# First full raw-Bass version of the GNN + GRU + layernorm kernel: five hand-synchronised engine streams, split-float32r matmuls, and a software pipeline over eight batches

A Trainium2 kernel in raw Bass, reviewed for correctness before it was run.

## The reference

~~~python
import numpy as np
import jax
import jax.numpy as jnp
def _softmax(x, axis=-1):
    return jax.nn.softmax(x, axis=axis)
def _gelu(x):
    return jax.nn.gelu(x, approximate=True)
def _silu(x):
    return jax.nn.silu(x)
def _sigmoid(x):
    return jax.nn.sigmoid(x)
def _layernorm(x, axis=-1, eps=1e-05):
    m = jnp.mean(x, axis=axis, keepdims=True)
    v = jnp.var(x, axis=axis, keepdims=True)
    return (x - m) / jnp.sqrt(v + eps)
def _scatter_add(tgt, idx, src, axis=0):
    return tgt.at[idx].add(src)
def _segment_sum(src, seg, n):
    return jax.ops.segment_sum(src, seg, n)
kernel_name = 'mk_adj_resnorm_d1_adj_r2_cbbc6d'
def setup_inputs(seed: int=0):
    np.random.seed(seed)
    _w = jnp.asarray
    def _rec_inputs():
        import jax
        import jax.numpy as jnp
        _gk = jax.random.key(seed)
        x = 7.22e-05 + 1 * jax.random.normal(jax.random.fold_in(_gk, 1), (8, 1024, 128), jnp.float32)
        _a = jax.random.bernoulli(jax.random.fold_in(_gk, 2), 0.015625, (8, 1024, 1024))
        _a = jnp.logical_or(_a, jnp.swapaxes(_a, -1, -2))
        _a = jnp.logical_or(_a, jnp.eye(1024, dtype=bool))
        _af = _a.astype(jnp.float32)
        adj = _af
        return (x, adj)
    x, adj = _rec_inputs()
    def _L0_gnn_setup():
        import jax, jax.numpy as jnp
        import numpy as np
        from jax import lax
        DIM = 128
        EPS = 1e-05
        def _bn(h, g, b, m, v):
            scale = g / jnp.sqrt(v + EPS)
            return h * scale[None, :, None] + (b - m * scale)[None, :, None]
        def _conv1d(h, w, pad):
            return lax.conv_general_dilated(h, w, window_strides=(1,), padding=[(pad, pad)], dimension_numbers=('NCH', 'OIH', 'NCH'))
        key = jax.random.key(seed)
        ks = jax.random.split(key, 16)
        bs, n, d = (16, 1024, DIM)
        s = 0.05
        return {'x': jax.random.normal(ks[0], (bs, n, d), jnp.float32), 'mask': jnp.ones((bs, n, n), jnp.float32), 'w_se': jax.random.normal(ks[1], (3, d), jnp.float32) * s, 'b_se': jnp.zeros((3,), jnp.float32), 'conv1_w': jax.random.normal(ks[2], (d, d, 1), jnp.float32) * s, 'bn1_g': jnp.ones((d,), jnp.float32), 'bn1_b': jnp.zeros((d,), jnp.float32), 'bn1_m': jnp.zeros((d,), jnp.float32), 'bn1_v': jnp.ones((d,), jnp.float32), 'conv2_w': jax.random.normal(ks[3], (d, d, 17), jnp.float32) * s, 'bn2_g': jnp.ones((d,), jnp.float32), 'bn2_b': jnp.zeros((d,), jnp.float32), 'bn2_m': jnp.zeros((d,), jnp.float32), 'bn2_v': jnp.ones((d,), jnp.float32), 'w_msg': jax.random.normal(ks[4], (d, d), jnp.float32) * s, 'b_msg': jnp.zeros((d,), jnp.float32), 'w_ih': jax.random.normal(ks[5], (3 * d, 2 * d), jnp.float32) * s, 'b_ih': jnp.zeros((3 * d,), jnp.float32), 'w_hh': jax.random.normal(ks[6], (3 * d, d), jnp.float32) * s, 'b_hh': jnp.zeros((3 * d,), jnp.float32)}
    _L0_gnn_all = _L0_gnn_setup()
    _L0_gnn_in = {k: v for k, v in _L0_gnn_all.items() if k in ('w_se', 'b_se', 'conv1_w', 'bn1_g', 'bn1_b', 'bn1_m', 'bn1_v', 'conv2_w', 'bn2_g', 'bn2_b', 'bn2_m', 'bn2_v', 'w_msg', 'b_msg', 'w_ih', 'b_ih', 'w_hh', 'b_hh')}
    del _L0_gnn_all
    return {'x': x, 'adj': adj, 'L0_gnn_w_se': _L0_gnn_in['w_se'], 'L0_gnn_b_se': _L0_gnn_in['b_se'], 'L0_gnn_conv1_w': _L0_gnn_in['conv1_w'], 'L0_gnn_bn1_g': _L0_gnn_in['bn1_g'], 'L0_gnn_bn1_b': _L0_gnn_in['bn1_b'], 'L0_gnn_bn1_m': _L0_gnn_in['bn1_m'], 'L0_gnn_bn1_v': _L0_gnn_in['bn1_v'], 'L0_gnn_conv2_w': _L0_gnn_in['conv2_w'], 'L0_gnn_bn2_g': _L0_gnn_in['bn2_g'], 'L0_gnn_bn2_b': _L0_gnn_in['bn2_b'], 'L0_gnn_bn2_m': _L0_gnn_in['bn2_m'], 'L0_gnn_bn2_v': _L0_gnn_in['bn2_v'], 'L0_gnn_w_msg': _L0_gnn_in['w_msg'], 'L0_gnn_b_msg': _L0_gnn_in['b_msg'], 'L0_gnn_w_ih': _L0_gnn_in['w_ih'], 'L0_gnn_b_ih': _L0_gnn_in['b_ih'], 'L0_gnn_w_hh': _L0_gnn_in['w_hh'], 'L0_gnn_b_hh': _L0_gnn_in['b_hh']}
def reference(x, adj, L0_gnn_w_se, L0_gnn_b_se, L0_gnn_conv1_w, L0_gnn_bn1_g, L0_gnn_bn1_b, L0_gnn_bn1_m, L0_gnn_bn1_v, L0_gnn_conv2_w, L0_gnn_bn2_g, L0_gnn_bn2_b, L0_gnn_bn2_m, L0_gnn_bn2_v, L0_gnn_w_msg, L0_gnn_b_msg, L0_gnn_w_ih, L0_gnn_b_ih, L0_gnn_w_hh, L0_gnn_b_hh):
    import jax
    import jax.numpy as jnp
    def _L0_gnn_ref(x, mask, w_se, b_se, conv1_w, bn1_g, bn1_b, bn1_m, bn1_v, conv2_w, bn2_g, bn2_b, bn2_m, bn2_v, w_msg, b_msg, w_ih, b_ih, w_hh, b_hh):
        import jax, jax.numpy as jnp
        import numpy as np
        from jax import lax
        DIM = 128
        EPS = 1e-05
        def _bn(h, g, b, m, v):
            scale = g / jnp.sqrt(v + EPS)
            return h * scale[None, :, None] + (b - m * scale)[None, :, None]
        def _conv1d(h, w, pad):
            return lax.conv_general_dilated(h, w, window_strides=(1,), padding=[(pad, pad)], dimension_numbers=('NCH', 'OIH', 'NCH'))
        d = x.shape[-1]
        xc = jnp.transpose(x, (0, 2, 1))
        h = _bn(_conv1d(xc, conv1_w, 0), bn1_g, bn1_b, bn1_m, bn1_v)
        h = jax.nn.relu(h)
        h = _bn(_conv1d(h, conv2_w, 8), bn2_g, bn2_b, bn2_m, bn2_v)
        x_conv = jnp.transpose(jax.nn.relu(h + xc), (0, 2, 1))
        s = x @ w_se.T + b_se
        sq = jnp.sum(s * s, axis=-1)
        dist = sq[:, :, None] + sq[:, None, :] - 2.0 * jnp.einsum('bnd,bmd->bnm', s, s)
        A = jnp.exp(-dist) * mask
        msg = jax.nn.relu(x @ w_msg.T + b_msg)
        x_nmp = jnp.einsum('bnm,bmd->bnd', A, msg)
        x_in = jnp.concatenate([x_conv, x_nmp], axis=-1)
        gi = x_in @ w_ih.T + b_ih
        gh = x @ w_hh.T + b_hh
        gi_r, gi_z, gi_n = (gi[..., :d], gi[..., d:2 * d], gi[..., 2 * d:])
        gh_r, gh_z, gh_n = (gh[..., :d], gh[..., d:2 * d], gh[..., 2 * d:])
        r = jax.nn.sigmoid(gi_r + gh_r)
        z = jax.nn.sigmoid(gi_z + gh_z)
        nn_ = jnp.tanh(gi_n + r * gh_n)
        return (1.0 - z) * nn_ + z * x
    x = _layernorm(x + _L0_gnn_ref(x, adj, L0_gnn_w_se, L0_gnn_b_se, L0_gnn_conv1_w, L0_gnn_bn1_g, L0_gnn_bn1_b, L0_gnn_bn1_m, L0_gnn_bn1_v, L0_gnn_conv2_w, L0_gnn_bn2_g, L0_gnn_bn2_b, L0_gnn_bn2_m, L0_gnn_bn2_v, L0_gnn_w_msg, L0_gnn_b_msg, L0_gnn_w_ih, L0_gnn_b_ih, L0_gnn_w_hh, L0_gnn_b_hh), axis=-1)
    return x
_drawn_inputs = setup_inputs
def setup_inputs(seed=0):
    import zlib
    import numpy as np
    out = dict(_drawn_inputs(seed))
    spreads = {'L0_gnn_b_se': (0.0, 0.8),
     'L0_gnn_bn1_g': (1.0, 0.6),
     'L0_gnn_bn1_b': (0.0, 0.56),
     'L0_gnn_bn1_m': (0.0, 0.496),
     'L0_gnn_bn1_v': (1.0, 0.6),
     'L0_gnn_bn2_g': (1.0, 0.6),
     'L0_gnn_bn2_b': (0.0, 0.8),
     'L0_gnn_bn2_m': (0.0, 0.794),
     'L0_gnn_bn2_v': (1.0, 0.6),
     'L0_gnn_b_msg': (0.0, 0.1),
     'L0_gnn_b_ih': (0.0, 0.312),
     'L0_gnn_b_hh': (0.0, 0.424)}
    factors = {}
    for name, (base, spread) in spreads.items():
        noise = np.random.default_rng([zlib.crc32(name.encode()), seed]).standard_normal(out[name].shape)
        drawn = base * np.exp(spread * noise) if base else spread * noise
        out[name] = jnp.asarray(drawn.astype(out[name].dtype))
    for name, factor in factors.items():
        out[name] = (out[name] * factor).astype(out[name].dtype)
    return out
~~~

## The kernel

A first version; none has passed the check yet.

The kernel computes the whole layer on chip, with the batch loop software-pipelined: while batch b goes through scores, masking, message sum and conv2, the gates and layernorm of b-1 and the first stages of b+1 fill the gaps. Each large matmul runs as three float32r passes over hi/lo splits, so accuracy stays near fp32. Pairwise distance is one K=16 matmul over augmented score rows, and the sigmoids are expressed through tanh. Monotonic semaphores order all engines, with peeled first and last batches around a `Fori` of two batches per trip.

~~~python
from contextlib import ExitStack
import concourse.bass as bass
from concourse import mybir
F32 = mybir.dt.float32
F32R = mybir.dt.float32r
ALU = mybir.AluOpType
ACT = mybir.ActivationFunctionType
AX = mybir.AxisListType
P = 128
TAPS = 17
PAD = TAPS // 2
EPS = 1e-5
KROWS = 16
ROFF = 32
SOFF = 4
BANK = 512
W_C1 = 0
W_MSG = W_C1 + P
W_SE = W_MSG + P
W_HH = W_SE + SOFF
W_IHC = W_HH + 3 * P
W_IHN = W_IHC + 3 * P
W_C2 = W_IHN + 3 * P
W_ALL = W_C2 + TAPS * P
(G1, B1, M1, V1, G2, B2, M2, V2, BI_R, BI_Z, BI_N, BH_R, BH_Z, BH_N) = range(14)
(SC1, SH1, SC2, SH2, HB_R, HB_Z, HB_N) = range(7)
def build(nc, xT, adjT, w_c1, w_msg, w_se, w_hh, w_ih, w_c2, vec, b_msg, b_se, out):
    B, D, N = xT.shape
    NC = N // P
    HALVES = N // BANK
    PAIR = 2
    SLOTS = NC // PAIR
    CPB = 4
    with ExitStack() as ctx:
        def sb(name, shape, dt=F32):
            return ctx.enter_context(nc.sbuf_tensor(name, shape, dt))
        def pb(name, shape):
            return ctx.enter_context(nc.psum_tensor(name, shape, F32))
        def sem(name):
            return ctx.enter_context(nc.semaphore(name))
        w_hi = sb("w_hi", [P, W_ALL], F32R)
        w_lo = sb("w_lo", [P, W_ALL], F32R)
        vecs = sb("vecs", [P, 14])
        dv = sb("dv", [P, 7])
        bmsg = sb("bmsg", [P, NC, P])
        bse = sb("bse", [P, NC, SOFF])
        ident = sb("ident", [P, P])
        bn_var = sb("bn_var", [P, 2])
        neg_half = sb("neg_half", [P, NC])
        adj_ring = sb("adj_ring", [P, SLOTS, PAIR, N])
        x_f = [sb(f"x_f{p}", [P, N]) for p in range(2)]
        x_hi = [sb(f"x_hi{p}", [P, N], F32R) for p in range(2)]
        x_lo = [sb(f"x_lo{p}", [P, N], F32R) for p in range(2)]
        x_gate = sb("x_gate", [P, N])
        h_f = sb("h_f", [P, N])
        h_hi = [sb(f"h_hi{p}", [P, N + 2 * PAD], F32R) for p in range(2)]
        h_lo = [sb(f"h_lo{p}", [P, N + 2 * PAD], F32R) for p in range(2)]
        msg_f = sb("msg_f", [P, N])
        msg_hi = [sb(f"msg_hi{p}", [P, N], F32R) for p in range(2)]
        msg_lo = [sb(f"msg_lo{p}", [P, N], F32R) for p in range(2)]
        a_f = [sb(f"a_f{k}", [P, N]) for k in range(2)]
        a_hi = [sb(f"a_hi{p}", [P, N], F32R) for p in range(2)]
        a_lo = [sb(f"a_lo{p}", [P, N], F32R) for p in range(2)]
        c_tmp = sb("c_tmp", [P, BANK])
        c_f = sb("c_f", [P, BANK])
        c_hi = sb("c_hi", [P, N], F32R)
        c_lo = sb("c_lo", [P, N], F32R)
        n_hi = sb("n_hi", [P, N], F32R)
        n_lo = sb("n_lo", [P, N], F32R)
        score_l = sb("score_l", [KROWS, N], F32R)
        score_r = sb("score_r", [KROWS, N], F32R)
        s_f = sb("s_f", [P, NC, SOFF])
        s_sq = sb("s_sq", [P, NC, SOFF])
        s_norm = sb("s_norm", [P, NC, 1])
        s_aug = sb("s_aug", [P, NC, P])
        gates = sb("gates", [P, max(3 * N, W_ALL)])
        w_f = gates[:, 0:W_ALL]
        g_r = gates[:, 0:N]
        g_z = gates[:, N:2 * N]
        g_n = gates[:, 2 * N:3 * N]
        stats = sb("stats", [P, NC, 6])
        norm_d = sb("norm_d", [P, NC])
        norm_m = sb("norm_m", [P, NC])
        norm_q = sb("norm_q", [P, NC])
        rstd = sb("rstd", [P, NC])
        y_out = sb("y_out", [P, NC, P])
        ps_s = pb("ps_s", [P, N])
        ps_n = pb("ps_n", [P, N])
        ps_c = pb("ps_c", [P, N])
        ps_m = pb("ps_m", [P, N])
        w_first_in = sem("w_first_in"); w_rest_in = sem("w_rest_in"); v_in = sem("v_in"); x_in = sem("x_in"); xg_in = sem("xg_in")
        adj_in = [sem(f"adj_in{q}") for q in range(SLOTS)]
        out_done = sem("out_done")
        ident_zero = sem("ident_zero"); ident_set = sem("ident_set")
        w_hi_set = sem("w_hi_set"); w_lo_set = sem("w_lo_set"); se_zero = sem("se_zero")
        consts_set = sem("consts_set"); bn_eps = sem("bn_eps"); bn_rstd = sem("bn_rstd")
        dv_step = sem("dv_step"); dv_set = sem("dv_set"); pads_set = sem("pads_set")
        scores_ready = sem("scores_ready"); nmp_done = sem("nmp_done"); conv2_ready = sem("conv2_ready")
        r_ready = sem("r_ready"); z_ready = sem("z_ready"); hn_ready = sem("hn_ready")
        in_ready = sem("in_ready"); conv1_ready = sem("conv1_ready"); msg_ready = sem("msg_ready")
        s_ready = sem("s_ready"); aug_ready = sem("aug_ready"); yT_ready = sem("yT_ready")
        exp_done = sem("exp_done"); a_hi_set = sem("a_hi_set"); x_hi_set = sem("x_hi_set")
        h_f_set = sem("h_f_set"); h_hi_set = sem("h_hi_set"); msg_hi_set = sem("msg_hi_set")
        c_f_set = sem("c_f_set"); c_hi_set = sem("c_hi_set"); n_hi_set = sem("n_hi_set")
        l_set = sem("l_set"); r_act = sem("r_act"); z_act = sem("z_act"); hn_act = sem("hn_act")
        n_act = sem("n_act")
        masked = sem("masked"); a_lo_set = sem("a_lo_set"); x_lo_set = sem("x_lo_set")
        h_lo_set = sem("h_lo_set"); msg_f_set = sem("msg_f_set"); msg_lo_set = sem("msg_lo_set")
        c_tmp_set = sem("c_tmp_set"); c_lo_set = sem("c_lo_set"); n_lo_set = sem("n_lo_set")
        s_f_set = sem("s_f_set"); s_step = sem("s_step"); aug_set = sem("aug_set")
        r_set = sem("r_set"); rn_set = sem("rn_set"); pre_n_set = sem("pre_n_set")
        y_step = sem("y_step"); y_set = sem("y_set"); stats_set = sem("stats_set")
        norm_step = sem("norm_step"); var_set = sem("var_set"); out_set = sem("out_set")
        rstd_set = sem("rstd_set")
        block = ctx.enter_context(nc.Block())
        def runs(eng, batch):
            batch(0, 0, True, False)
            with eng.Fori(0, (B - 2) // 2) as i:
                batch(i * 2 + 1, 1, False, False)
                batch(i * 2 + 2, 0, False, False)
            batch(B - 1, (B - 1) % 2, False, True)
        @block.sync
        def _(sp):
            def load_x(b, p):
                sp.dma_start(x_f[p][:], xT[b]).then_inc(x_in, 16)
            def load_adj(b, q):
                src = adjT[b, q * PAIR * P:(q + 1) * PAIR * P, :].rearrange("(j p) n -> p j n", p=P)
                sp.dma_start(adj_ring[:, q], src).then_inc(adj_in[q], 16)
            load_x(0, 0)
            sp.dma_start(w_f[:, W_C1:W_C1 + P], w_c1).then_inc(w_first_in, 16)
            sp.dma_start(w_f[:, W_MSG:W_MSG + P], w_msg).then_inc(w_first_in, 16)
            sp.dma_start(w_f[:, W_SE:W_SE + 3], w_se).then_inc(w_first_in, 16)
            sp.dma_start(vecs[:], vec).then_inc(v_in, 16)
            for c in range(NC):
                sp.dma_start(bmsg[:, c, :], b_msg.partition_broadcast(P)).then_inc(v_in, 16)
                sp.dma_start(bse[:, c, 0:3], b_se.partition_broadcast(P)).then_inc(v_in, 16)
            sp.dma_start(w_f[:, W_C2:W_ALL], w_c2).then_inc(w_rest_in, 16)
            load_adj(0, 0)
            sp.dma_start(w_f[:, W_HH:W_HH + 3 * P], w_hh).then_inc(w_rest_in, 16)
            sp.dma_start(w_f[:, W_IHC:W_IHC + 3 * P], w_ih[0:P, :]).then_inc(w_rest_in, 16)
            sp.dma_start(w_f[:, W_IHN:W_IHN + 3 * P], w_ih[P:2 * P, :]).then_inc(w_rest_in, 16)
            for q in range(1, SLOTS):
                load_adj(0, q)
            def load_x_gate(g):
                sp.wait_ge(y_set, g)
                sp.dma_start(x_gate[:], xT[g]).then_inc(xg_in, 16)
            def store(g):
                sp.wait_ge(out_set, g + 1)
                sp.dma_start(out[g].rearrange("(c p) d -> p c d", p=P), y_out[:]).then_inc(out_done, 16)
            def batch(b, p, first, last):
                if not last:
                    if first:
                        sp.wait_ge(x_lo_set, 1)
                    else:
                        sp.wait_ge(c_tmp_set, b * HALVES)
                    load_x(b + 1, 1 - p)
                if not first:
                    load_x_gate(b - 1)
                if not last:
                    for q in range(SLOTS):
                        sp.wait_ge(masked, b * NC + PAIR * (q + 1))
                        load_adj(b + 1, q)
                if not first:
                    store(b - 1)
            runs(sp, batch)
            load_x_gate(B - 1)
            store(B - 1)
            sp.wait_ge(out_done, 16 * B)
        @block.tensor
        def _(pe):
            def three(outs, w0, w1, rhs_hi, rhs_lo, first, last):
                w_h, w_l = w_hi[:, w0:w1], w_lo[:, w0:w1]
                for lhs, rhs, k in ((w_h, rhs_hi, 0), (w_h, rhs_lo, 1), (w_l, rhs_hi, 2)):
                    for o, r in zip(outs, rhs):
                        mm = pe.matmul(o, lhs, r, start=(first and k == 0), stop=(last and k == 2))
                return mm
            def banks(t, off=0):
                return [t[:, off + h * BANK:off + (h + 1) * BANK] for h in range(HALVES)]
            def scores(b, c):
                if c == 0:
                    pe.wait_ge(l_set, b + 1)
                    pe.wait_ge(r_set, b + 1)
                else:
                    pe.wait_ge(masked, b * NC + c)
                for o, r in zip(banks(ps_s), banks(score_r)):
                    mm = pe.matmul(o, score_l[:, c * P:(c + 1) * P], r, start=True, stop=True)
                mm.then_inc(scores_ready, 1)
            def sum_messages(b, p, c, first):
                if c == 0:
                    pe.wait_ge(msg_lo_set, b + 1)
                    if not first:
                        pe.wait_ge(n_lo_set, b)
                pe.wait_ge(a_lo_set, b * NC + c + 1)
                m_h, m_l = (t[p][:, c * P:(c + 1) * P] for t in (msg_hi, msg_lo))
                a_h, a_l = banks(a_hi[c % 2]), banks(a_lo[c % 2])
                for lhs, rhs, k in ((m_h, a_h, 0), (m_h, a_l, 1), (m_l, a_h, 2)):
                    for o, r in zip(banks(ps_n), rhs):
                        mm = pe.matmul(o, lhs, r, start=(c == 0 and k == 0), stop=(c == NC - 1 and k == 2))
                mm.then_inc(nmp_done, 1)
            conv_passes = [(k, s) for k in range(TAPS) for s in range(3)]
            parts = NC // HALVES
            per_part = -(-len(conv_passes) // parts)
            def conv2(b, p, c, first):
                half, part = divmod(c, parts)
                if c == 0:
                    pe.wait_ge(h_lo_set, b + 1)
                if part == 0 and not first:
                    pe.wait_ge(c_tmp_set, (b - 1) * HALVES + half + 1)
                for n in range(part * per_part, min((part + 1) * per_part, len(conv_passes))):
                    k, s = conv_passes[n]
                    w = (w_lo if s == 2 else w_hi)[:, W_C2 + k * P:W_C2 + (k + 1) * P]
                    h = (h_lo if s == 1 else h_hi)[p][:, half * BANK + k:half * BANK + k + BANK]
                    mm = pe.matmul(ps_c[:, half * BANK:(half + 1) * BANK], w, h,
                                   start=(n == 0), stop=(n == len(conv_passes) - 1))
                if part == parts - 1:
                    mm.then_inc(conv2_ready, 1)
            def conv1(n, p):
                pe.wait_ge(x_lo_set, n + 1)
                three(banks(ps_m), W_C1, W_C1 + P, banks(x_hi[p]), banks(x_lo[p]),
                      True, True).then_inc(conv1_ready, 1)
            def by_node(n, p, ps, w0, width):
                for c in range(NC):
                    o = ps[:, c * width:(c + 1) * width]
                    for k, (x, w) in enumerate(((x_hi, w_hi), (x_hi, w_lo), (x_lo, w_hi))):
                        mm = pe.matmul(o, x[p][:, c * P:(c + 1) * P], w[:, w0:w0 + width],
                                       start=(k == 0), stop=(k == 2))
                return mm
            def score_operands(n):
                pe.wait_ge(aug_set, n + 1)
                for c in range(NC):
                    mm = pe.transpose(ps_s[:, c * P:(c + 1) * P], s_aug[:, c, :], ident[:])
                mm.then_inc(aug_ready, 1)
            def gate_hn(g, p, any_before):
                if any_before:
                    pe.wait_ge(out_set, g)
                three(banks(ps_m), W_HH + 2 * P, W_HH + 3 * P, banks(x_hi[p]), banks(x_lo[p]),
                      True, True).then_inc(hn_ready, 1)
            def gate_rz(g, p, j, ready):
                three(banks(ps_m), W_HH + j * P, W_HH + (j + 1) * P, banks(x_hi[p]), banks(x_lo[p]),
                      True, False)
                three(banks(ps_m), W_IHC + j * P, W_IHC + (j + 1) * P, banks(c_hi), banks(c_lo),
                      False, False)
                three(banks(ps_m), W_IHN + j * P, W_IHN + (j + 1) * P, banks(n_hi), banks(n_lo),
                      False, True).then_inc(ready, 1)
            def gate_r(g, p):
                pe.wait_ge(hn_act, g + 1)
                pe.wait_ge(c_lo_set, (g + 1) * HALVES)
                pe.wait_ge(n_lo_set, g + 1)
                gate_rz(g, p, 0, r_ready)
            def gate_z(g, p):
                pe.wait_ge(r_act, g + 1)
                gate_rz(g, p, 1, z_ready)
            def gate_in(g):
                pe.wait_ge(z_act, g + 1)
                three(banks(ps_m), W_IHC + 2 * P, W_IHC + 3 * P, banks(c_hi), banks(c_lo), True, False)
                three(banks(ps_m), W_IHN + 2 * P, W_IHN + 3 * P, banks(n_hi), banks(n_lo),
                      False, True).then_inc(in_ready, 1)
            def turn_y(g):
                pe.wait_ge(y_set, g + 1)
                for c in range(NC):
                    mm = pe.transpose(ps_m[:, c * P:(c + 1) * P], g_r[:, c * P:(c + 1) * P], ident[:])
                mm.then_inc(yT_ready, 1)
            def batch(b, p, first, last):
                for c in range(NC):
                    if c == NC - 1 and not last:
                        pe.wait_ge(s_f_set, b + 2)
                    scores(b, c)
                    if c == 0 and not first:
                        sum_messages(b - 1, 1 - p, NC - 1, False)
                    if not first:
                        if c == 1:
                            gate_hn(b - 1, 1 - p, True)
                        if c == 2:
                            gate_r(b - 1, 1 - p)
                        if c == 3:
                            gate_z(b - 1, 1 - p)
                        if c == 4:
                            gate_in(b - 1)
                    if c == 5 and not last:
                        if not first:
                            pe.wait_ge(pre_n_set, b)
                        conv1(b + 1, 1 - p)
                    if c == 6 and not last:
                        pe.wait_ge(h_hi_set, b + 2)
                        by_node(b + 1, 1 - p, ps_m, W_MSG, P).then_inc(msg_ready, 1)
                    if c == 7:
                        if not last:
                            pe.wait_ge(msg_f_set, b + 2)
                        if not first:
                            turn_y(b - 1)
                    conv2(b, p, c, first)
                    if c > 0:
                        sum_messages(b, p, c - 1, first)
                    if c == 6 and not last:
                        pe.wait_ge(masked, b * NC + c + 1)
                        by_node(b + 1, 1 - p, ps_s, W_SE, SOFF).then_inc(s_ready, 1)
                    if c == 7 and not last:
                        pe.wait_ge(masked, (b + 1) * NC)
                        score_operands(b + 1)
            pe.wait_ge(ident_set, 1)
            pe.wait_ge(w_lo_set, 1)
            conv1(0, 0)
            pe.wait_ge(h_hi_set, 1)
            by_node(0, 0, ps_m, W_MSG, P).then_inc(msg_ready, 1)
            by_node(0, 0, ps_s, W_SE, SOFF).then_inc(s_ready, 1)
            score_operands(0)
            pe.wait_ge(w_lo_set, 2)
            pe.wait_ge(pads_set, 4)
            pe.wait_ge(msg_f_set, 1)
            runs(pe, batch)
            p = (B - 1) % 2
            sum_messages(B - 1, p, NC - 1, False)
            gate_hn(B - 1, p, True)
            gate_r(B - 1, p)
            gate_z(B - 1, p)
            gate_in(B - 1)
            turn_y(B - 1)
        @block.scalar
        def _(act):
            def exps(b, c):
                act.wait_ge(scores_ready, b * NC + c + 1)
                act.activation(ps_s[:], ps_s[:], ACT.Exp, scale=-1.0).then_inc(exp_done, 1)
            def a_high(b, c, first):
                if not (first and c < 2):
                    act.wait_ge(nmp_done, b * NC + c - 1)
                act.wait_ge(masked, b * NC + c + 1)
                act.copy(a_hi[c % 2][:], a_f[c % 2][:]).then_inc(a_hi_set, 1)
            def x_high(n, p, reused):
                act.wait_ge(x_in, 16 * (n + 1))
                if reused:
                    act.wait_ge(z_ready, n - 1)
                act.copy(x_hi[p][:], x_f[p][:]).then_inc(x_hi_set, 1)
            def h_high(n, p, reused, prev):
                act.wait_ge(conv1_ready, n + 1)
                if prev:
                    act.wait_ge(h_lo_set, n)
                act.activation(h_f[:], ps_m[:], ACT.Relu, bias=dv[:, SH1:SH1 + 1],
                               scale=dv[:, SC1:SC1 + 1]).then_inc(h_f_set, 1)
                if reused:
                    act.wait_ge(conv2_ready, (n - 1) * HALVES)
                act.activation(h_hi[p][:, PAD:PAD + N], ps_m[:], ACT.Relu, bias=dv[:, SH1:SH1 + 1],
                               scale=dv[:, SC1:SC1 + 1]).then_inc(h_hi_set, 1)
            def msg_high(n, p, reused):
                act.wait_ge(msg_f_set, n + 1)
                if reused:
                    act.wait_ge(nmp_done, (n - 1) * NC)
                act.activation(msg_hi[p][:], msg_f[:], ACT.Relu).then_inc(msg_hi_set, 1)
            def left_operand(n):
                act.wait_ge(aug_ready, n + 1)
                act.copy(score_l[:], ps_s[0:KROWS, :]).then_inc(l_set, 1)
            def c_high(n, half, prev):
                act.wait_ge(c_tmp_set, n * HALVES + half + 1)
                if prev or half:
                    act.wait_ge(c_lo_set, n * HALVES + half)
                act.activation(c_f[:], c_tmp[:], ACT.Relu, bias=dv[:, SH2:SH2 + 1]).then_inc(c_f_set, 1)
                if prev:
                    act.wait_ge(in_ready, n)
                act.activation(c_hi[:, half * BANK:(half + 1) * BANK], c_tmp[:], ACT.Relu,
                               bias=dv[:, SH2:SH2 + 1]).then_inc(c_hi_set, 1)
            def n_high(n, prev):
                act.wait_ge(nmp_done, (n + 1) * NC)
                if prev:
                    act.wait_ge(in_ready, n)
                act.copy(n_hi[:], ps_n[:]).then_inc(n_hi_set, 1)
            def act_hn(g):
                act.wait_ge(hn_ready, g + 1)
                act.wait_ge(y_set, g)
                act.activation(g_n, ps_m[:], ACT.Identity, bias=dv[:, HB_N:HB_N + 1],
                               scale=0.5).then_inc(hn_act, 1)
            def act_r(g):
                act.wait_ge(r_ready, g + 1)
                act.wait_ge(yT_ready, g)
                act.activation(g_r, ps_m[:], ACT.Tanh, bias=dv[:, HB_R:HB_R + 1],
                               scale=0.5).then_inc(r_act, 1)
            def act_z(g):
                act.wait_ge(z_ready, g + 1)
                act.activation(g_z, ps_m[:], ACT.Tanh, bias=dv[:, HB_Z:HB_Z + 1],
                               scale=0.5).then_inc(z_act, 1)
            def act_n(g):
                act.wait_ge(pre_n_set, g + 1)
                act.activation(g_r, g_r, ACT.Tanh, bias=vecs[:, BI_N:BI_N + 1]).then_inc(n_act, 1)
            def batch(b, p, first, last):
                for c in range(NC):
                    exps(b, c)
                    a_high(b, c, first)
                    if not first:
                        if c == 0:
                            c_high(b - 1, 1, True)
                            n_high(b - 1, True)
                        if c == 1:
                            act_hn(b - 1)
                        if c == 2:
                            act_r(b - 1)
                        if c == 3:
                            act_z(b - 1)
                    if c == 4 and not last:
                        x_high(b + 1, 1 - p, not first)
                    if c == 4 and not first:
                        act_n(b - 1)
                    if c == 5 and not last:
                        h_high(b + 1, 1 - p, not first, True)
                    if c == 6:
                        if not last:
                            msg_high(b + 1, 1 - p, not first)
                        c_high(b, 0, not first)
                    if c == 7 and not last:
                        left_operand(b + 1)
            x_high(0, 0, False)
            act.wait_ge(dv_set, 1)
            h_high(0, 0, False, False)
            msg_high(0, 0, False)
            left_operand(0)
            runs(act, batch)
            c_high(B - 1, 1, True)
            n_high(B - 1, True)
            act_hn(B - 1)
            act_r(B - 1)
            act_z(B - 1)
            act_n(B - 1)
        @block.vector
        def _(dve):
            def mask(b, c, first):
                if not (first and c < 2):
                    dve.wait_ge(a_lo_set, b * NC + c - 1)
                dve.wait_ge(exp_done, b * NC + c + 1)
                if c % PAIR == 0:
                    dve.wait_ge(adj_in[c // PAIR], 16 * (b + 1))
                dve.tensor_tensor(a_f[c % 2][:], ps_s[:], adj_ring[:, c // PAIR, c % PAIR, :],
                                  ALU.mult).then_inc(masked, 1)
            def a_low(b, c):
                dve.wait_ge(a_hi_set, b * NC + c + 1)
                dve.tensor_tensor(a_lo[c % 2][:], a_f[c % 2][:], a_hi[c % 2][:].bitcast(F32),
                                  ALU.subtract).then_inc(a_lo_set, 1)
            def x_low(n, p):
                dve.wait_ge(x_hi_set, n + 1)
                dve.tensor_tensor(x_lo[p][:], x_f[p][:], x_hi[p][:].bitcast(F32),
                                  ALU.subtract).then_inc(x_lo_set, 1)
            def h_low(n, p):
                dve.wait_ge(h_hi_set, n + 1)
                dve.tensor_tensor(h_lo[p][:, PAD:PAD + N], h_f[:], h_hi[p][:, PAD:PAD + N].bitcast(F32),
                                  ALU.subtract).then_inc(h_lo_set, 1)
            def msg_full(n, prev):
                if prev:
                    dve.wait_ge(msg_lo_set, n)
                dve.wait_ge(msg_ready, n + 1)
                dve.tensor_tensor(msg_f[:], ps_m[:], bmsg[:].rearrange("p c d -> p (c d)"),
                                  ALU.add).then_inc(msg_f_set, 1)
            def msg_low(n, p):
                dve.wait_ge(msg_hi_set, n + 1)
                dve.scalar_tensor_tensor(out=msg_lo[p][:], in0=msg_f[:], scalar=0.0,
                                         in1=msg_hi[p][:].bitcast(F32), op0=ALU.max,
                                         op1=ALU.subtract).then_inc(msg_lo_set, 1)
            STEPS = 10
            def score_rows(n, prev):
                def rows(a, z, right=False):
                    o = ROFF if right else 0
                    return s_aug[:, :, o + a:o + z]
                def done(ins, k):
                    ins.then_inc(s_step, 1)
                    return n * STEPS + k
                if prev:
                    dve.wait_ge(aug_set, n)
                dve.wait_ge(s_ready, n + 1)
                dve.tensor_tensor(s_f[:], ps_s[:, 0:NC * SOFF].rearrange("p (c k) -> p c k", c=NC),
                                  bse[:], ALU.add).then_inc(s_f_set, 1)
                dve.wait_ge(s_f_set, n + 1)
                done(dve.tensor_tensor(s_sq[:], s_f[:], s_f[:], ALU.mult), 1)
                at_hi = done(dve.tensor_copy(rows(0, 3).bitcast(F32R), s_f[:, :, 0:3]), 2)
                dve.wait_ge(s_step, at_hi)
                at_norm = done(dve.tensor_reduce(s_norm[:], s_sq[:, :, 0:3], AX.X, ALU.add), 3)
                at_lo = done(dve.tensor_tensor(rows(3, 6).bitcast(F32R), s_f[:, :, 0:3], rows(0, 3),
                                               ALU.subtract), 4)
                dve.wait_ge(s_step, at_norm)
                at_qhi = done(dve.tensor_copy(rows(12, 13).bitcast(F32R), s_norm[:]), 5)
                dve.wait_ge(s_step, at_lo)
                done(dve.tensor_copy(rows(6, 12), rows(0, 6)), 6)
                dve.wait_ge(s_step, at_qhi)
                at_qlo = done(dve.tensor_tensor(rows(13, 14).bitcast(F32R), s_norm[:], rows(12, 13),
                                                ALU.subtract), 7)
                done(dve.tensor_scalar(rows(0, 6, True), rows(0, 6), -2.0, None, ALU.mult), 8)
                done(dve.tensor_scalar(rows(6, 9, True), rows(3, 6), -2.0, None, ALU.mult), 9)
                done(dve.tensor_scalar(rows(9, 12, True), rows(0, 3), -2.0, None, ALU.mult), 10)
                dve.wait_ge(s_step, at_qlo)
                dve.tensor_copy(rows(14, 16, True), rows(12, 14)).then_inc(aug_set, 1)
            def right_operand(n):
                dve.wait_ge(aug_ready, n + 1)
                dve.tensor_copy(score_r[:], ps_s[ROFF:ROFF + KROWS, :]).then_inc(r_set, 1)
            def c_temp(n, p, half):
                dve.wait_ge(conv2_ready, n * HALVES + half + 1)
                cols = slice(half * BANK, (half + 1) * BANK)
                dve.scalar_tensor_tensor(out=c_tmp[:], in0=ps_c[:, cols], scalar=dv[:, SC2:SC2 + 1],
                                         in1=x_f[p][:, cols], op0=ALU.mult,
                                         op1=ALU.add).then_inc(c_tmp_set, 1)
            def c_low(n, half):
                dve.wait_ge(c_hi_set, n * HALVES + half + 1)
                cols = slice(half * BANK, (half + 1) * BANK)
                dve.tensor_tensor(c_lo[:, cols], c_f[:], c_hi[:, cols].bitcast(F32),
                                  ALU.subtract).then_inc(c_lo_set, 1)
            def n_low(n):
                dve.wait_ge(n_hi_set, n + 1)
                dve.tensor_tensor(n_lo[:], ps_n[:], n_hi[:].bitcast(F32), ALU.subtract).then_inc(n_lo_set, 1)
            def reset_n(g):
                dve.wait_ge(r_act, g + 1)
                dve.scalar_tensor_tensor(out=g_n, in0=g_r, scalar=1.0, in1=g_n, op0=ALU.add,
                                         op1=ALU.mult).then_inc(rn_set, 1)
            def pre_n(g):
                dve.wait_ge(in_ready, g + 1)
                dve.wait_ge(rn_set, g + 1)
                dve.tensor_tensor(g_r, ps_m[:], g_n, ALU.add).then_inc(pre_n_set, 1)
            def blend(g):
                dve.wait_ge(n_act, g + 1)
                dve.wait_ge(xg_in, 16 * (g + 1))
                dve.tensor_tensor(g_n, x_gate[:], g_r, ALU.subtract).then_inc(y_step, 1)
                dve.wait_ge(y_step, 3 * g + 1)
                dve.scalar_tensor_tensor(out=g_z, in0=g_z, scalar=1.0, in1=g_n, op0=ALU.add,
                                         op1=ALU.mult).then_inc(y_step, 1)
                dve.wait_ge(y_step, 3 * g + 2)
                dve.scalar_tensor_tensor(out=g_r, in0=g_z, scalar=0.5, in1=g_r, op0=ALU.mult,
                                         op1=ALU.add).then_inc(y_step, 1)
            def add_x(g):
                dve.wait_ge(y_step, 3 * g + 3)
                dve.tensor_tensor(g_r, g_r, x_gate[:], ALU.add).then_inc(y_set, 1)
            NORM_STEPS = 6
            def norm_stats(g):
                dve.wait_ge(out_set, g)
                dve.wait_ge(yT_ready, g + 1)
                for c in range(NC):
                    ins = dve.bn_stats(stats[:, c, :], ps_m[:, c * P:(c + 1) * P])
                ins.then_inc(stats_set, 1)
                me, qe, mo, qo = (stats[:, :, k] for k in (1, 2, 4, 5))
                half = P // 2
                dve.wait_ge(stats_set, g + 1)
                dve.tensor_tensor(norm_d[:], me, mo, ALU.subtract).then_inc(norm_step, 1)
                dve.tensor_tensor(norm_m[:], me, mo, ALU.add).then_inc(norm_step, 1)
                dve.tensor_tensor(norm_q[:], qe, qo, ALU.add).then_inc(norm_step, 1)
                dve.wait_ge(norm_step, NORM_STEPS * g + 2)
                dve.tensor_tensor(norm_d[:], norm_d[:], norm_d[:], ALU.mult).then_inc(norm_step, 1)
                dve.tensor_scalar(norm_m[:], norm_m[:], 0.5, None, ALU.mult).then_inc(norm_step, 1)
                dve.wait_ge(norm_step, NORM_STEPS * g + 4)
                dve.scalar_tensor_tensor(out=norm_q[:], in0=norm_d[:], scalar=half / 2, in1=norm_q[:],
                                         op0=ALU.mult, op1=ALU.add).then_inc(norm_step, 1)
                dve.wait_ge(norm_step, NORM_STEPS * g + 6)
                dve.tensor_scalar(rstd[:], norm_q[:], 1.0 / P, EPS, ALU.mult, ALU.add).then_inc(var_set, 1)
            def norm_apply(g):
                dve.wait_ge(rstd_set, g + 1)
                dve.wait_ge(out_done, 16 * g)
                for c in range(NC):
                    ins = dve.tensor_scalar(y_out[:, c, :], ps_m[:, c * P:(c + 1) * P],
                                            norm_m[:, c:c + 1], rstd[:, c:c + 1], ALU.subtract, ALU.mult)
                ins.then_inc(out_set, 1)
            def batch(b, p, first, last):
                for c in range(NC):
                    mask(b, c, first)
                    if c == 0 and not first:
                        c_temp(b - 1, 1 - p, 1)
                    a_low(b, c)
                    if not first:
                        if c == 0:
                            c_low(b - 1, 1)
                            n_low(b - 1)
                        if c == 2:
                            reset_n(b - 1)
                    if c == 4 and not last:
                        x_low(b + 1, 1 - p)
                    if not first:
                        if c == 4:
                            pre_n(b - 1)
                        if c == 5:
                            blend(b - 1)
                            add_x(b - 1)
                    if c == 5 and not last:
                        h_low(b + 1, 1 - p)
                    if c == 6:
                        c_temp(b, p, 0)
                        if not last:
                            msg_full(b + 1, True)
                            msg_low(b + 1, 1 - p)
                        c_low(b, 0)
                        if not last:
                            score_rows(b + 1, True)
                    if c == 7:
                        if not first:
                            norm_stats(b - 1)
                        if not last:
                            right_operand(b + 1)
                        if not first:
                            norm_apply(b - 1)
            for p in range(2):
                for t in (h_hi, h_lo):
                    dve.memset(t[p][:, 0:PAD].bitcast(F32), 0.0)
                    dve.memset(t[p][:, PAD + N:].bitcast(F32), 0.0).then_inc(pads_set, 1)
            dve.memset(s_aug[:], 0.0).then_inc(se_zero, 1)
            dve.wait_ge(se_zero, 1)
            dve.memset(s_aug[:, :, 14:16], 1.0)
            dve.memset(s_aug[:, :, ROFF + 12:ROFF + 14], 1.0)
            dve.memset(bse[:, :, 3:4], 0.0)
            dve.memset(w_f[:, W_SE + 3:W_SE + 4], 0.0).then_inc(se_zero, 1)
            x_low(0, 0)
            def split_weights(w0, w1, k):
                dve.tensor_copy(w_hi[:, w0:w1], w_f[:, w0:w1]).then_inc(w_hi_set, 1)
                dve.wait_ge(w_hi_set, k)
                dve.tensor_tensor(w_lo[:, w0:w1], w_f[:, w0:w1], w_hi[:, w0:w1].bitcast(F32),
                                  ALU.subtract).then_inc(w_lo_set, 1)
            dve.wait_ge(se_zero, 2)
            dve.wait_ge(w_first_in, 16 * 3)
            split_weights(W_C1, W_SE + SOFF, 1)
            dve.wait_ge(v_in, 16 * (1 + 2 * NC))
            dve.tensor_scalar(bn_var[:], vecs[:, V1:V2 + 1:V2 - V1], EPS, None, ALU.add).then_inc(bn_eps, 1)
            dve.wait_ge(bn_rstd, 1)
            for k, (g, b, m, sc, sh) in enumerate(((G1, B1, M1, SC1, SH1), (G2, B2, M2, SC2, SH2))):
                dve.tensor_tensor(dv[:, sc:sc + 1], vecs[:, g:g + 1], bn_var[:, k:k + 1],
                                  ALU.mult).then_inc(dv_step, 1)
                dve.wait_ge(dv_step, 2 * k + 1)
                dve.tensor_tensor(bn_var[:, k:k + 1], vecs[:, m:m + 1], dv[:, sc:sc + 1],
                                  ALU.mult).then_inc(dv_step, 1)
                dve.wait_ge(dv_step, 2 * k + 2)
                dve.tensor_tensor(dv[:, sh:sh + 1], vecs[:, b:b + 1], bn_var[:, k:k + 1], ALU.subtract)
            dve.tensor_tensor(dv[:, HB_R:HB_Z + 1], vecs[:, BI_R:BI_Z + 1], vecs[:, BH_R:BH_Z + 1],
                              ALU.add).then_inc(dv_step, 1)
            dve.wait_ge(dv_step, 5)
            dve.tensor_scalar(dv[:, HB_R:HB_Z + 1], dv[:, HB_R:HB_Z + 1], 0.5, None, ALU.mult)
            dve.tensor_scalar(dv[:, HB_N:HB_N + 1], vecs[:, BH_N:BH_N + 1], 0.5, None,
                              ALU.mult).then_inc(dv_set, 1)
            h_low(0, 0)
            msg_full(0, False)
            msg_low(0, 0)
            score_rows(0, False)
            right_operand(0)
            dve.wait_ge(w_rest_in, 16 * 4)
            split_weights(W_HH, W_ALL, 2)
            runs(dve, batch)
            c_temp(B - 1, (B - 1) % 2, 1)
            c_low(B - 1, 1)
            n_low(B - 1)
            reset_n(B - 1)
            pre_n(B - 1)
            blend(B - 1)
            add_x(B - 1)
            norm_stats(B - 1)
            norm_apply(B - 1)
        @block.gpsimd
        def _(pool):
            pool.memset(neg_half[:], -0.5).then_inc(consts_set, 1)
            pool.memset(ident[:], 0.0).then_inc(ident_zero, 1)
            pool.wait_ge(ident_zero, 1)
            pool.affine_select(out=ident[:], in_=ident[:], compare_op=ALU.not_equal, fill=1.0, base=0,
                               pattern=[[-1, P]], channel_multiplier=1).then_inc(ident_set, 1)
            pool.wait_ge(consts_set, 1)
            pool.wait_ge(bn_eps, 1)
            pool.tensor_tensor(bn_var[:], bn_var[:], neg_half[:, 0:2], ALU.pow).then_inc(bn_rstd, 1)
            def norm_scale(g):
                pool.wait_ge(var_set, g + 1)
                pool.tensor_tensor(rstd[:], rstd[:], neg_half[:], ALU.pow).then_inc(rstd_set, 1)
            with pool.Fori(0, B) as g:
                norm_scale(g)
_ORDER = ["xT", "adjT", "w_c1", "w_msg", "w_se", "w_hh", "w_ih", "w_c2", "vec", "b_msg", "b_se"]
def kernel(**inputs):
    import numpy as np
    import concourse.bacc as bacc
    from concourse.bass_utils import run_bass_kernel_spmd
    a = {k.replace("L0_gnn_", ""): np.asarray(v) for k, v in inputs.items()}
    d = a["x"].shape[-1]
    arrays = {
        "xT": a["x"].transpose(0, 2, 1),
        "adjT": a["adj"].transpose(0, 2, 1),
        "w_c1": a["conv1_w"][:, :, 0].T,
        "w_msg": a["w_msg"].T,
        "w_se": a["w_se"].T,
        "w_hh": a["w_hh"].T,
        "w_ih": a["w_ih"].T,
        "w_c2": a["conv2_w"].transpose(1, 2, 0).reshape(d, -1),
        "vec": np.stack([a["bn1_g"], a["bn1_b"], a["bn1_m"], a["bn1_v"],
                         a["bn2_g"], a["bn2_b"], a["bn2_m"], a["bn2_v"],
                         *a["b_ih"].reshape(3, d), *a["b_hh"].reshape(3, d)], axis=1),
        "b_msg": a["b_msg"],
        "b_se": a["b_se"],
    }
    arrays = {k: np.ascontiguousarray(v) for k, v in arrays.items()}
    nc = bacc.Bacc("TRN2", target_bir_lowering=False, num_devices=1)
    args = [nc.dram_tensor(f"{n}_in", arrays[n].shape, F32, kind="ExternalInput").ap() for n in _ORDER]
    out = nc.dram_tensor("out", a["x"].shape, F32, kind="ExternalOutput").ap()
    build(nc, *args, out)
    r = run_bass_kernel_spmd(nc, [{f"{n}_in": arrays[n] for n in _ORDER}], core_ids=[0])
    return r.results[0]["out"]
~~~

## The check

The check is the build for the chip, then a run in the instruction-level simulator with its race detector on. The run must end, and the outputs must be finite and agree with the reference within bounds. The ways it can end:

A. it passes
B. a data race: two accesses to the same memory (SBUF, PSUM or DRAM) that nothing orders, a PSUM bank conflict among them
C. a semaphore race: a wait that different increments can meet, or an increment or clear that is not ordered with a wait and can change what the wait sees
D. deadlock or hang: instructions wait on each other for ever, whether the build finds the cycle, the simulator stops, or the run times out
E. NaN or inf turns up in an output or on the way
F. wrong values: finite, but they differ from the reference by more than the check allows
G. a read of memory that was never written or still holds another tile's data, or an access out of bounds
H. the build refuses the kernel: no space, an operand or instruction that the hardware rules do not allow, or a check of the builder such as low-precision accumulation
I. the chip stops the program with an error

## The review, before the run

**Space.** The SBUF tensors sum to 212,620 bytes per partition, about 212,704 with 32-byte padding. The Trainium skill's SBUF page leaves about 208 KiB (212,992 bytes) after the descriptor scratch. It fits by under 300 bytes. PSUM is four [128,1024] fp32 tensors, exactly eight banks.

**ps_s.** `scores` for c>0 waits `masked >= b*NC+c`. At c=6, `by_node` waits for mask 6. At c=7, `scores` also waits `s_f_set >= b+2`. `score_operands` waits `masked >= (b+1)*NC`, and the next c=0 waits `l_set` and `r_set`. All ordered.
`left_operand` (ACT, partitions 0-15) and `right_operand` (DVE, partitions 32-47) both wake on `aug_ready` and read the same banks unordered. The skill's PSUM page allows two engines in one bank if their quadrants differ, and these do. A detector keyed on bank alone would object.

**ps_m.** The chain is gate_hn (`out_set >= g`), gate_r (`hn_act`), gate_z (`r_act`), gate_in (`z_act`), conv1 (`pre_n_set >= b`), messages (`h_hi_set >= b+2`), turn_y (`msg_f_set`, `y_set`), then norm. Batch 0 and the last batch skip stages, but the remaining waits cover the previous reader.

**ps_n, ps_c.** Message 0 waits `n_lo_set >= b`. Conv2 part 0 waits `c_tmp_set` for its own half, and the other half is a different bank. The 51 conv passes split 13/13/13/12, with start and stop on the first and last pass. Each interleaved accumulation group has its own bank.

**Double buffers.**
- `a_hi`/`a_lo`: `nmp_done >= b*NC+c-1` frees the buffer used two chunks back.
- `a_f`: `a_lo_set` of c-2 implies the ACT copy was done.
- `x_hi`: `z_ready >= n-1` is the last use, because gate_in reads no x.
- `h_hi`: `conv2_ready >= (n-1)*2`. `msg_hi`: `nmp_done >= (n-1)*8`.
- `x_f`: reloaded after `c_tmp_set >= 2b`, its last reader.
- `c_hi`, `n_hi`: `in_ready >= n`. `g_r`: `yT_ready >= g`. `g_n`: `y_set >= g`.
- `w_f` aliases the gates. ACT first writes there after `hn_ready`, and PE had already waited `w_lo_set >= 2`.

**Same-engine DVE hazards.** Step counts are 10, 3 and 6 per batch, and the waits match: `s_step` 2/3/4/5/7, `y_step` 3g+1..3, `norm_step` 6g+2/4/6. `a_low` and `msg_low` are ordered through ACT.

**DMA semaphores.** x, x_gate, each adj slot and the store have one transfer in flight each. Grouped loads wait for the full total (48, 272, 64).

**Deadlock.** One steady-state batch was walked across all five streams, then prologue, first, last and tail. At c=6 the cross-waits among `msg_full`, `msg_high`, `c_high`, `c_low` and `score_rows` resolve in issue order. SP's `store(b-1)` comes after all adj loads for b+1, so it starves no mask.

**Math.** Left rows 12-13 (q) meet ones, 14-15 (ones) meet q, and rows 6-11 give the hi·lo cross terms, so the result is the distance. `adjT` matches the transposed A. `(1+tanh)*0.5*gh_n` is r·gh_n, and `n + 0.5*(1+tz)*(x-n)` is the GRU blend. Even/odd merging uses 64·64/128 = 32 = `half/2`. The tap offset `half*BANK + k` agrees with PAD 8.

**Uninitialised reads.** Four pads are counted by `pads_set`. The `s_aug` filler, the fourth `bse` column and the fourth score weight are zeroed.

**Least trust: builder rules.** `h_hi`/`h_lo` pads are zeroed through `.bitcast(F32)` but consumed by float32r matmuls, while every other such operand is written as F32R; a strict producer check could refuse that. Many waits take loop-register expressions, which leans on register allocation, and SBUF has little slack. None of these breaks a stated rule.

Chances: A 0.56, B 0.12, C 0.02, D 0.04, E 0.01, F 0.05, G 0.02, H 0.17, I 0.01.

Forecast: A

## The result

The version passed the check.

## Why

The run decides only that the build accepted the kernel and that the simulator run showed none of the listed faults. No earlier try or ablation is shown, so the broken variants below are reasoned from the code and are not run.

**ps_s, the most reused buffer.** At c=6 `by_node(b + 1, 1 - p, ps_s, W_SE, SOFF)` writes its first 32 columns after `pe.wait_ge(masked, b * NC + c + 1)`. For b=3 that is 31. The wait inside `scores(3, 7)` is also 31, so it adds nothing. Only `pe.wait_ge(s_f_set, b + 2)`, here 5, keeps the last scores from overwriting the projections before DVE reads them. Without it there would be a race. The transposes then wait for `masked` 32, and the next batch waits for `l_set` and `r_set` 5.

**Reading the transposed rows.** ACT reads partitions 0–15 and DVE reads 32–47 of the same banks, both released by `aug_ready`. The Trainium skill's PSUM page counts collisions by bank and 32-partition quadrant, and `ROFF = 32` puts the reads in different quadrants. With an offset of 16 they would share one. The pass does not tell whether the detector exempts them by quadrant or because both are reads.

**ps_m.** `conv1` for the next batch reuses the banks of `gate_in`. Its `x_lo_set` wait is not enough, because DVE issues `x_low` before `pre_n` in chunk 4. `pe.wait_ge(pre_n_set, b)` closes the gap. Without it `conv1` could replace the candidate gate's sum before it is read.

**ps_n.** `sum_messages(b, p, 0, ...)` starts a new group with `start`. DVE issues `a_low(b, 0)` before `n_low(b - 1)`, so the `a_lo_set` wait does not show that the old sum has been read. `pe.wait_ge(n_lo_set, b)` orders it, and `n_low` itself waits for ACT's `n_hi_set`.

**Masked chunk buffers.** `a_high` waits for `nmp_done` b·8+c−1, which is reached when chunk c−2 has been summed. One less would name chunk c−3 and leave the reuse to another chain: `exps(b, c)`, earlier in ACT's order, waits for scores that PE issues after the sum of chunk c−2, and matmuls complete in program order.

**Accumulation groups.** In `three`, the interleaved groups sit one to a bank. In `by_node`, a group ends before the next `start` in that bank. The 51 passes of `conv2` split 13/13/13/12, with `start` on the first and `stop` on the last.

**Weights.** `right_operand(0)` precedes the second `split_weights`, so the `r_set` wait of the first scores does not show that those weights are split. `pe.wait_ge(w_lo_set, 2)` is what holds `conv2(0, ...)` for its weights.

**Load counts.** In the peeled first batch, `sp.wait_ge(x_lo_set, 1)` keeps x(0) and x(1) from sharing `x_in` in flight. Otherwise a wait for 16 could be met by parts of both.

**Numbers.** The augmented rows pair hi·hi, lo·lo and both cross terms, with norms against ones, giving the distance. Merging even and odd statistics uses 64·64/128 = 32, which is `half / 2`.

**Not settled.** The result gives no error margin. It also does not say whether the builder checks the producers of float32r operands: pads zeroed through `.bitcast(F32)` were accepted, for whatever reason.

## On a chip

A chip run is not shown, and nothing shown settles how the hardware rounds float32r, on which the hi/lo splits depend. By the skill pages, Exp and Tanh are table approximations with generation budgets of 400 and 4 ULP, and the same-bank reads by ACT and DVE should be clean because their quadrants differ.

## The review in hindsight

The forecast was right. The deciding step was to trace each PSUM buffer through its chain of readers with wait values, above all the `s_f_set >= b+2` wait at c=7 and the `pre_n_set >= b` wait before `conv1`.

The worry that a "detector keyed on bank alone would object" did not come true. It was rightly weighed against the quadrant rule. The worry about the pads zeroed through a bitcast was stated as a possible builder check. It shares the 0.17 for H with the worries about register allocation and SBUF space, which fits a rule that no text showed.

One weakness is that the deadlock paragraph says one steady-state batch "was walked across all five streams" and quotes hardly any of the waits. A reader cannot recheck it without redoing the work. The space count of 212,620 bytes does follow from the declarations.

## What to carry to other kernels

When one PSUM buffer serves several stages, list its writers and readers in each engine's program order and find the wait or chain of waits that orders each reuse; in this kernel, in each batch but the last, the `masked` wait before the chunk-7 scores repeats a value already reached, and only `s_f_set` protects the projections. Where two engines read one PSUM bank at once, check that their partitions have no quadrant in common, since the skill's PSUM page counts read against read as a collision. Where one semaphore counts successive DMAs, allow one in flight or wait for the full total.
